# A change to a kernel

A Trainium2 kernel in Tile. Each change is traced through the code before it is run; then its result is given, and at the end why.

## The inputs

From the reference program:

~~~python
kernel_name = 'mk_seq_postln_d2_jaxref_r8_47fc44'
~~~

The reference program's inputs, by name, type and shape:

~~~text
L0_attn_hidden_states: float32 [4, 256, 256]
L0_attn_Wq: float32 [3072, 256]
L0_attn_Wk: float32 [3072, 256]
L0_attn_Wv: float32 [2048, 256]
L0_attn_Wo: float32 [256, 2048]
L0_ffn_W1: float32 [1024, 256]
L0_ffn_W2: float32 [256, 1024]
L0_ffn_W3: float32 [1024, 256]
L1_attn_norm1_w: float32 [256]
L1_attn_wq: float32 [256, 128]
L1_attn_wk: float32 [256, 128]
L1_attn_wv: float32 [256, 256]
L1_attn_w_ig: float32 [256, 8]
L1_attn_b_ig: float32 [8]
L1_attn_w_fg: float32 [256, 8]
L1_attn_b_fg: float32 [8]
L1_attn_w_og: float32 [256, 256]
L1_attn_mh_w: float32 [256]
L1_attn_w_out: float32 [256, 256]
L1_attn_norm2_w: float32 [256]
L1_attn_w_gate: float32 [256, 1024]
L1_attn_w_up: float32 [256, 1024]
L1_attn_w_down: float32 [1024, 256]
L1_ffn_w_gate: int8 [256, 1024]
L1_ffn_w_up: int8 [256, 1024]
L1_ffn_w_down: int8 [1024, 256]
L1_ffn_s_gate: float32 [1024]
L1_ffn_s_up: float32 [1024]
L1_ffn_s_down: float32 [256]
~~~

## The kernel

This version passes the check below. Parts that the changes do not touch are left out, as marked.

~~~python
import contextlib
import itertools
import math
from contextlib import ExitStack
import concourse.bass as bass
import concourse.tile as tile
from concourse import mybir
from concourse._compat import with_exitstack
F32 = mybir.dt.float32
I32 = mybir.dt.int32
F32R = mybir.dt.float32r
AF = mybir.ActivationFunctionType
ALU = mybir.AluOpType
AX = mybir.AxisListType
P = 128
B, S, D = 4, 256, 256
NT = B * S
NJ = NT // P
KC = D // P
H0, DN, DR = 16, 128, 64
NPAIR = H0 // 2
FF = 1024
NH = FF // P
HALF = NT // 2
NJH = HALF // P
H1, DQK, DV1 = 8, 16, 32
HG = H1 // 2
CAP = 15.0
LN_EPS = 1e-5
RMS_EPS = 1e-6
NEG = -1e30
RSQRT_MAGIC = float(0x5F3759DF)
SWAP = [i ^ 1 for i in range(32)]
@with_exitstack
def tile_two_layers(ctx: ExitStack, tc: tile.TileContext, a: dict, out: bass.AP):
    nc = tc.nc
    const = ctx.enter_context(tc.tile_pool(name="const", bufs=1))
    small = ctx.enter_context(tc.tile_pool(name="small", bufs=3))
    psum = ctx.enter_context(tc.tile_pool(name="psum", bufs=2, space=bass.MemoryType.PSUM))
    def bank(tag):
        return psum.tile([P, 512], F32, tag=tag, name=f"ps_{tag}")
    def rsqrt(v, n, scale, eps):
        ve = small.tile([P, n], F32, tag="rs_v", name="rs_v")
        nc.vector.tensor_scalar(ve, v, scale, eps, ALU.mult, ALU.add)
        sh = small.tile([P, n], I32, tag="rs_sh", name="rs_sh")
        nc.vector.tensor_single_scalar(sh, ve.bitcast(I32), 1, ALU.logical_shift_right)
        y = small.tile([P, n], F32, tag="rs_y", name="rs_y")
        nc.vector.tensor_scalar(y.bitcast(I32), sh, -1.0, RSQRT_MAGIC, ALU.mult, ALU.add)
        nc.vector.tensor_scalar_mul(ve, ve, -0.5)
        t = small.tile([P, n], F32, tag="rs_t", name="rs_t")
# ... lines 51 to 54 left out
        return y
    def mm_k(ps, lhs, rhs, n):
        for i in range(n):
            last = nc.tensor.matmul(ps, lhsT=lhs(i), rhs=rhs(i), start=(i == 0), stop=(i == n - 1))
        return last
    wts = tc.alloc_tile_pool(name="wts", bufs=1, side="right")
    attn = tc.alloc_tile_pool(name="attn", bufs=2)
    xT = attn.tile([P, KC, NT], F32, tag="xT", name="xT", bufs=1)
    zeros = lambda n: nc.const_aps.tensor(0.0, [P, n])
    ps = bank("pt")
    for _ in range(5):
        nc.tensor.matmul(ps[:, 0:256], lhsT=zeros(P), rhs=zeros(256), start=True, stop=True)
    cst = const.tile([P, 1024], F32, tag="cst", name="cst")
    def load_tables():
        for h in range(2):
            for x in range(2):
                rows = slice(h * DR + x, (h + 1) * DR, 2)
                src = a["cst"][h * DR + x * 32 : h * DR + (x + 1) * 32, 0:512]
                nc.sync.dma_start(cst[rows, 0:512], src)
    def load_pair(p):
        w = attn.tile([P, KC, 3 * 384], F32, tag="w", name="w_qkv", bufs=2)
        if p == 0:
# ... lines 77 to 82 left out
            nc.sync.dma_start(cst[:, 512:1024], a["cst"][:, 640:1152])
        else:
            nc.sync.dma_start(w[:, :, 0:1024], a["w_qkv"][p])
        wr = attn.tile([P, KC, 2, P], F32, tag="wr", name="w_rot")
# ... lines 87 to 93 left out
    def load_output(p):
        wo = attn.tile([P, 2, D], F32, tag="wo", name="w_o")
        nc.sync.dma_start(wo, a["w_o"][p])
        return wo
# ... lines 98 to 100 left out
    nc.sync.dma_start(xT[:, :, HALF:], a["xT"][:, :, HALF:])
    w_os = {0: load_output(0)}
    cos, sin = cst[:, 0:256], cst[:, 256:512]
    had = cst[:, 512:640]
    mask = cst[:, 640:768]
    ident = cst[:, 896:1024]
    acc = [wts.tile([P, NJH, D], F32, tag=f"acc{n}", name=f"acc{n}") for n in range(2)]
    for n in range(2):
        nc.sync.dma_start(acc[n], a["x"][:, n * NJH : (n + 1) * NJH, :])
    weights[1], w_os[1] = load_pair(1), load_output(1)
    def ff_weight(name, engine=nc.sync, dtype=F32):
        tiled = [P, NH, D] if name in ("w2", "w_down", "q_down") else [P, KC, FF]
        t = wts.tile(tiled, dtype, tag="ff", name=name, bufs=7)
        src = a[name]
        engine.dma_start(t, src.bitcast(mybir.dt.int8) if src.dtype == I32 else src)
        return t
    xsum = wts.tile([P, 2, 4, S], F32, tag="ff", name="xsum", bufs=7)
    wsums = [wts.tile([P, 4, 4 * P], F32, tag="ff", name=f"wsum{k}", bufs=7) for k in range(2)]
    w2b = wts.tile([P, NH, D], F32, tag="ff", name="w2b", bufs=7)
    w2, w1, w3 = (ff_weight(k) for k in ("w2", "w1", "w3"))
    QSCALE = 1.0 / math.sqrt(DN)
    RSCALE = 1.0 / math.sqrt(DR)
    rotated = {}
    QB, XB = P // 32, S // 32
    nothing = lambda: None
    def projections(h):
        p, n = divmod(h, 2)
        w, wr = weights[p]
        qn = attn.tile([P, 2, HALF], F32, tag="qn", name="qn")
        kn = attn.tile([P, 2, HALF], F32, tag="kn", name="kn")
        qr = attn.tile([P, HALF], F32, tag="qr", name="qr")
        kr = attn.tile([P, HALF], F32, tag="kr", name="kr")
        v = attn.tile([P, NJH, 2 * P], F32, tag="v", name="v")
        def product(wcols):
            ps = bank("mm")
            mm_k(ps, wcols, lambda i: xT[:, i, n * HALF : (n + 1) * HALF], KC)
            return ps
        def rope(k, scale, dst):
            ps = product(lambda i: wr[:, i, k, :])
            raw = attn.tile([P, HALF], F32, tag="raw", name="rope_raw", bufs=3)
            nc.scalar.mul(raw, ps, scale)
            swp = attn.tile([P, HALF], F32, tag="swp", name="rope_swp", bufs=3)
            nc.vector.stream_shuffle(swp, raw, SWAP)
            by_b = lambda t: t.rearrange("p (b s) -> p b s", s=S)
            cs, sn = (t.unsqueeze(1).to_broadcast([P, 2, S]) for t in (cos, sin))
            nc.gpsimd.tensor_tensor(by_b(raw), by_b(raw), cs, ALU.mult)
            nc.gpsimd.tensor_tensor(by_b(swp), by_b(swp), sn, ALU.mult)
            rotated[h] = nc.gpsimd.tensor_tensor(dst, raw, swp, ALU.add)
        def nope_q2():
            ps = [bank("mm") for _ in range(2)]
            for i in range(KC):
                for e in range(2):
                    nc.tensor.matmul(
                        ps[e], lhsT=w[:, i, e * P : (e + 1) * P], rhs=xT[:, i, n * HALF : (n + 1) * HALF],
                        start=(i == 0), stop=(i == KC - 1),
                    )
            for e in range(2):
                nc.scalar.mul(qn[:, e, :], ps[e], QSCALE)
        def nope_q(e):
            ps = product(lambda i: w[:, i, e * P : (e + 1) * P])
            return nc.scalar.mul(qn[:, e, :], ps, QSCALE)
        def nope_k(e):
            ps = product(lambda i: w[:, i, 384 + e * P : 384 + (e + 1) * P])
            return nc.scalar.copy(kn[:, e, :], ps)
        def values(jj):
            ps = bank("mm")
            for t in range(2):
                j = n * NJH + 2 * jj + t
                mm_k(
                    ps[:, t * 256 : (t + 1) * 256],
                    lambda i: xT[:, i, j * P : (j + 1) * P],
                    lambda i: w[:, i, 768:1024],
                    KC,
                )
            return nc.vector.tensor_copy(
                v[:, 2 * jj : 2 * jj + 2, :], ps.rearrange("p (t d) -> p t d", t=2)
            )
        units = [lambda: rope(0, RSCALE, qr), lambda: rope(1, 1.0, kr)]
        units += [lambda e=e: nope_q(e) for e in range(2)] if h else [nope_q2, nothing]
        units += [lambda e=e: nope_k(e) for e in range(2)]
        units += [lambda jj=jj: values(jj) for jj in range(2)]
        return (qn, kn, qr, kr, v), units
    def input_sums(n):
        tok = lambda b: slice((2 * n + b) * S, (2 * n + b + 1) * S)
        one, two, three, four = (xsum[:, n, m, :] for m in range(4))
        nc.vector.tensor_tensor(one, xT[:, 0, tok(1)], xT[:, 0, tok(0)], ALU.subtract)
        nc.vector.tensor_tensor(two, xT[:, 1, tok(1)], one, ALU.subtract)
        nc.vector.tensor_tensor(three, xT[:, 1, tok(1)], xT[:, 0, tok(1)], ALU.subtract)
        return nc.vector.tensor_tensor(four, xT[:, 1, tok(0)], two, ALU.subtract)
    def weight_sums(p):
        w, wr = weights[p]
        sums = wsums[p % 2]
        plain = lambda i, c: w[:, i, :].rearrange("p (g c x) -> p g c x", g=3, c=3)[:, :, c, :]
        rot = lambda i, c: wr[:, i, c, :]
        for at, three in (
            (lambda m: sums[:, m, 0:384].rearrange("p (g x) -> p g x", g=3), plain),
            (lambda m: sums[:, m, 384:512], rot),
        ):
            nc.vector.tensor_tensor(at(0), three(0, 1), three(1, 1), ALU.add)
            nc.vector.tensor_tensor(at(1), at(0), three(0, 0), ALU.subtract)
            nc.vector.tensor_tensor(at(2), three(0, 0), three(0, 1), ALU.subtract)
            nc.vector.tensor_tensor(at(3), three(1, 0), at(1), ALU.subtract)
    def fast_projections(h):
        p, n = divmod(h, 2)
        w, wr = weights[p]
        qn = attn.tile([P, 2, HALF], F32, tag="qn", name="qn")
        kn = attn.tile([P, 2, HALF], F32, tag="kn", name="kn")
        qr = attn.tile([P, HALF], F32, tag="qr", name="qr")
        kr = attn.tile([P, HALF], F32, tag="kr", name="kr")
        v = attn.tile([P, NJH, 2 * P], F32, tag="v", name="v")
        batch = lambda b: slice(b * S, (b + 1) * S)
        raw = []
        def rotary(c, b):
            if not raw:
                raw.extend(attn.tile([P, HALF], F32, tag="raw", name="rope_raw", bufs=3) for _ in range(2))
            return raw[c][:, batch(b)]
        def turn(c):
            swp = attn.tile([P, HALF], F32, tag="swp", name="rope_swp", bufs=3)
            with tc.issue_after(settled["softmax"].ins):
                nc.vector.stream_shuffle(swp, raw[c], SWAP)
            by_b = lambda t: t.rearrange("p (b s) -> p b s", s=S)
            cs, sn = (t.unsqueeze(1).to_broadcast([P, 2, S]) for t in (cos, sin))
            nc.gpsimd.tensor_tensor(by_b(raw[c]), by_b(raw[c]), cs, ALU.mult)
            nc.gpsimd.tensor_tensor(by_b(swp), by_b(swp), sn, ALU.mult)
            rotated[h] = nc.gpsimd.tensor_tensor((qr, kr)[c], raw[c], swp, ALU.add)
        def group(which):
            at = (0, 384, 768, None)[which]
            if which == 3:
                block = lambda c, i: wr[:, i, c, :]
            else:
                block = lambda c, i: w[:, i, at + c * P : at + (c + 1) * P]
            dst = (
                lambda c, b: qn[:, c, batch(b)],
# ... lines 234 to 239 left out
        def factors(g, m):
            which, block = g[0], g[1]
            tok = lambda i, b: xT[:, i, (2 * n + b) * S : (2 * n + b + 1) * S]
            s = lambda k: wsums[p % 2][:, k - 1, which * P : (which + 1) * P]
            t = lambda k: xsum[:, n, k - 1, :]
            return {
                1: lambda: (block(0, 0), tok(0, 0)),
                2: lambda: (block(0, 1), tok(1, 0)),
                3: lambda: (s(4), tok(1, 1)),
                4: lambda: (block(1, 1), t(4)),
                5: lambda: (s(1), t(1)),
                6: lambda: (s(2), t(2)),
                7: lambda: (s(3), t(3)),
            }[m]()
        def pair_of_groups(tag, which):
            groups = [group(x) for x in which]
            found = {}
            def products(name, m, start):
                if start and name not in found:
                    found[name] = bank(tag)
                ps = found[name]
                for k, g in enumerate(groups):
                    wt, x = factors(g, m)
                    if g[0] == 2:
                        for j in range(2):
                            nc.tensor.matmul(
                                ps[:, k * S + j * P : k * S + (j + 1) * P],
                                lhsT=x[:, j * P : (j + 1) * P], rhs=wt,
                                start=(start and not k and not j), stop=True, skip_group_check=True,
                            )
                    else:
                        nc.tensor.matmul(
                            ps[:, k * S : (k + 1) * S], lhsT=wt, rhs=x,
                            start=(start and not k), stop=True, skip_group_check=True,
                        )
            def seen(name, k, g):
                ps = found[name][:, k * S : (k + 1) * S]
                return ps.rearrange("p (j d) -> p j d", j=2) if g[0] == 2 else ps
            def copy(c, b):
                for k, g in enumerate(groups):
                    scale = g[3][c]
                    if scale == 1.0:
                        last = nc.scalar.copy(g[2](c, b), seen("x", k, g))
                    else:
                        last = nc.scalar.mul(g[2](c, b), seen("x", k, g), scale)
                return last
            def add(c, b):
                for k, g in enumerate(groups):
                    scale, to = g[3][c], g[2](c, b)
                    if scale == 1.0:
                        last = nc.vector.tensor_tensor(to, seen("y", k, g), to, ALU.add)
                    else:
                        last = nc.vector.scalar_tensor_tensor(
                            to, seen("y", k, g), scale, to, ALU.mult, ALU.add
                        )
                return last
            def first():
                products("x", 1, True)
                return copy(0, 0)
            def second():
                products("y", 2, True)
                return add(0, 0)
            def sixth():
                products("x", 6, False)
                return copy(1, 0)
            def seventh():
                products("y", 7, True)
            def fifth():
                products("x", 5, False)
                last = copy(1, 1)
                add(1, 1)
                return last
            def third():
                products("x", 3, False)
                last = copy(0, 1)
                if 3 in which:
                    turn(0)
                return last
            def fourth():
                products("y", 4, False)
                add(1, 0)
                if 3 in which:
                    turn(1)
# ... lines 323 to 326 left out
    def scores(t, batches):
        qn, kn, qr, kr, _ = t
        ps = {bb: [bank(("sc", "pt")[bb]) for _ in range(2)] for bb in batches}
        queries = lambda bb, qt: slice(bb * S + qt * P, bb * S + (qt + 1) * P)
        keys = lambda bb: slice(bb * S, (bb + 1) * S)
        for bb in batches:
            for e in range(2):
                for qt in range(2):
                    nc.tensor.matmul(
                        ps[bb][e][:, qt * S : (qt + 1) * S],
                        lhsT=qn[:, e, queries(bb, qt)], rhs=kn[:, e, keys(bb)],
                        start=(qt == 0), stop=False, skip_group_check=True,
                    )
        for bb in batches:
            for qt in range(2):
                for e in range(2):
                    rows = slice(e * DR, (e + 1) * DR)
                    nc.tensor.matmul(
                        ps[bb][e][:, qt * S : (qt + 1) * S],
                        lhsT=qr[rows, queries(bb, qt)], rhs=kr[rows, keys(bb)],
                        start=False, stop=(qt == 1), skip_group_check=True,
                    )
        return ps
    def maxima(ps):
        nmax = small.tile([P, 2], F32, tag="nmax", name="nmax", bufs=5)
        nc.vector.tensor_reduce(
            nmax, ps.rearrange("p (t k) -> p t k", t=2), AX.X, ALU.max, negate=True
        )
        return nmax
    def exponentials(ps, nmax):
        pr = attn.tile([P, 2, S], F32, tag="pr", name="pr", bufs=5)
        rsum = small.tile([P, 2], F32, tag="rsum", name="rsum", bufs=5)
        for qt in range(2):
            nc.scalar.activation(
                pr[:, qt, :], ps[:, qt * S : (qt + 1) * S], AF.Exp,
                bias=nmax[:, qt : qt + 1], accum_out=rsum[:, qt : qt + 1],
            )
        return pr, rsum
    def normalized(pr, rsum):
        rinv = small.tile([P, 2], F32, tag="rinv", name="rinv")
        nc.vector.reciprocal(rinv, rsum)
        for qt in range(2):
            nc.vector.tensor_scalar(
                pr[:, qt, :], pr[:, qt, :], rinv[:, qt : qt + 1], None, ALU.mult
            )
        return pr
    def block_transposed(pr, e, cross):
        return nc.vector.transpose(cross[:, :, e], pr.rearrange("p t (x i) -> p x t i", i=32))
    def spread(cross):
        prT = attn.tile([P, 2, 2, QB, 2, 2, 32], F32, tag="prT", name="prT")
        for c in range(QB):
            for r in range(QB):
                nc.sync.dma_start(
                    prT[32 * r : 32 * r + 32, :, :, c],
                    cross[32 * c : 32 * c + 32, :, r : XB : QB],
                )
        return {
            bb: [lambda kt, bb=bb, e=e: prT[:, bb, kt, :, e].rearrange("p c t q -> p t c q") for e in range(2)]
            for bb in range(2)
        }
    def crossing():
        return attn.tile([P, 2, XB, 2, 2, 32], F32, tag="cross", name="cross")
    def transposed_probs(pr):
        ps = bank("pt")
        for kt in range(2):
            for qt in range(2):
                nc.tensor.transpose(
                    ps[:, kt * S + qt * P : kt * S + (qt + 1) * P],
                    pr[:, qt, kt * P : (kt + 1) * P],
                    ident,
                )
        prT = attn.tile([P, 2, S], F32, tag="raw", name="prT_pe", bufs=3)
        nc.scalar.copy(prT, ps.rearrange("p (t q) -> p t q", t=2))
        return lambda kt: prT[:, kt, :]
    def weighted(t, bb, e, probs, po):
        mm_k(
            po[:, e * S : (e + 1) * S],
            lambda i: t[4][:, 2 * bb + i, e * P : (e + 1) * P],
            probs,
            2,
        )
    def output_product(h, bb, po):
        oT = attn.tile([P, 2, S], F32, tag="oT", name="oT")
        nc.scalar.copy(oT, po.rearrange("p (e s) -> p e s", e=2))
        p, n = divmod(h, 2)
        def halves():
            ps = bank("mm")
            for t in range(2):
                mm_k(
                    ps[:, t * D : (t + 1) * D],
                    lambda i: oT[:, i, t * P : (t + 1) * P],
                    lambda i: w_os[p][:, i, :],
                    2,
                )
                if not t:
                    yield
            rows = acc[n][:, 2 * bb : 2 * bb + 2, :]
            yield nc.vector.tensor_tensor(rows, ps.rearrange("p (t d) -> p t d", t=2), rows, ALU.add)
        steps = halves()
        return lambda: next(steps, None)
    settled = {}
    behind = lambda ins: tc.issue_after(ins.ins)
    def first_block(t, units):
        u = iter(units)
        unit = lambda: next(u, nothing)()
        ps = scores(t, (0, 1))
        crossed = crossing()
        def finish(bb, e, found):
            return block_transposed(normalized(*found), e, crossed[:, bb])
        top = [maxima(ps[0][e]) for e in range(2)]
        for e in range(2):
            done = finish(0, e, exponentials(ps[0][e], top[e]))
            evicted = unit()
        with behind(done):
            top = [maxima(ps[1][e]) for e in range(2)]
        with behind(evicted):
            found = [exponentials(ps[1][e], top[e]) for e in range(2)]
        unit()
        unit()
        for e in range(2):
            done = finish(1, e, found[e])
        with behind(done):
            for n in range(2):
                settled["block"] = input_sums(n)
        return spread(crossed)
    ORDER = "A1 A2 V00 A6 V01 A7 A5 B1 B2 A3 A4 B6 B7 V10 B5 V11 O0 B3 O0 B4 O1 O1".split()
    ORDER1 = "A1 A2 B1 B2 A6 A7 B6 B7 A5 B5 V00 A3 V01 A4 B3 B4 V10 V11 O0 O0 O1 O1".split()
    def fast_block(h, t, probs, prev, steps):
        ps = scores(t, (0, 1))
        crossed = crossing()
        po, outs, last = {}, {}, {}
        top = [maxima(ps[bb][e]) for bb in range(2) for e in range(2)]
        found = [exponentials(ps[0][0], top[0])]
        def finish(k):
            bb, e = divmod(k, 2)
            return block_transposed(normalized(*found[k]), e, crossed[:, bb])
        finish(0)
        for step in ORDER1 if h == 1 else ORDER:
            if step[0] == "V":
                bb, e = int(step[1]), int(step[2])
                if not e:
                    po[bb] = bank("ot")
                weighted(prev, bb, e, probs[bb][e], po[bb])
                if e:
                    outs[bb] = output_product(h - 1, bb, po[bb])
            elif step[0] == "O":
                settled["block"] = outs[int(step[1])]()
            else:
                last[step] = steps[step]()
            if step == "A1":
                found.append(exponentials(ps[0][1], top[1]))
            elif step == "A2":
                with behind(last["A2"]):
                    finish(1)
                with behind(last["A1"]):
                    found.append(exponentials(ps[1][0], top[2]))
            elif step == "A6":
                with behind(last["A6"]):
                    found.append(exponentials(ps[1][1], top[3]))
            elif step == "A7":
                finish(2)
            if step in ("A5", "B2") and "A5" in last and "B2" in last:
                with behind(last["B2"]):
                    settled["softmax"] = finish(3)
                out = spread(crossed)
        return out
    NB = 2 * NPAIR
    tiles, units = projections(0)
    after_it, more = projections(1)
    for u in units[2:6] + units[0:2] + units[6:] + more[0:4]:
        u()
    units = more[4:]
    probs, prev = None, None
    for h in range(NB - 1):
        for p in range(1, NPAIR):
            if h == max(1, 2 * p - 2):
                with tc.issue_after(settled["block"].ins):
                    weight_sums(p)
        probs = fast_block(h, tiles, probs, prev, units) if h else first_block(tiles, units)
        if h % 2 == 0:
            if 0 < h < NB - 2:
                w_os[h // 2 + 1] = load_output(h // 2 + 1)
            if h // 2 + 2 < NPAIR:
                weights[h // 2 + 2] = load_pair(h // 2 + 2)
        prev, tiles = tiles, after_it
        if h + 2 < NB:
            after_it, units = fast_projections(h + 2)
    ps = {}
    prs = {}
    rest = []
    for bb in range(2):
        ps.update(scores(tiles, (bb,)))
        top = [maxima(ps[bb][e]) for e in range(2)]
        prs[bb] = [normalized(*exponentials(ps[bb][e], top[e])) for e in range(2)]
        po = bank("ot")
        for e in range(2):
            weighted(prev, bb, e, probs[bb][e], po)
        rest.append(output_product(NB - 2, bb, po))
    for f in rest:
        f()
        f()
    src, dst = w2, w2b
    with tc.issue_after(rotated[6].ins):
        for h in (1, 2, 4):
            pairs = [(c, c + h) for c in range(NH) if not c & h]
            for lo, hi in pairs:
                nc.gpsimd.tensor_tensor(dst[:, lo, :], src[:, lo, :], src[:, hi, :], ALU.add)
# ... lines 534 to 536 left out
    for c in range(NH // 2):
        ps = bank("sc")
        nc.tensor.matmul(
            ps, lhsT=had, rhs=src[:, 2 * c : 2 * c + 2, :].rearrange("p c d -> p (c d)"),
            start=True, stop=True,
        )
        nc.scalar.mul(
# ... lines 544 to 547 left out
    for bb in range(2):
        po = bank("ot")
        for e, got in enumerate([transposed_probs(pr) for pr in prs[bb]]):
            weighted(tiles, bb, e, got, po)
        rest.append(output_product(NB - 1, bb, po))
    for f in rest:
        f()
        f()
    attn.release()
    late = ctx.enter_context(tc.tile_pool(name="late", bufs=1))
    work = ctx.enter_context(tc.tile_pool(name="work", bufs=2))
    mix = tc.alloc_tile_pool(name="mix", bufs=1, side="right")
    dram = ctx.enter_context(tc.tile_pool(name="dram", bufs=1, space=bass.MemoryType.DRAM))
    halves = range(2)
    turns = {"d": itertools.cycle(("mm", "sc")), "m": itertools.cycle(("pt", "ot"))}
    def bank(tag):
        return psum.tile([P, 512], F32, tag=next(turns[tag]), name=f"ps_{tag}")
    def load(name, shape):
        t = late.tile(list(shape), F32, tag=name, name=name)
        nc.sync.dma_start(t, a[name])
        return t
    w_if = late.tile([P, KC, 64], F32, tag="w_if", name="w_if")
    nc.gpsimd.memset(w_if, 0.0)
    nc.sync.dma_start(w_if[:, :, 0:40], a["w_if"])
    b_if = late.tile([P, 1], F32, tag="b_if", name="b_if")
    nc.gpsimd.memset(b_if, 0.0)
    for bb in range(2):
# ... lines 575 to 579 left out
    w_qk = late.tile([P, KC, 2, P], F32, tag="w_qk", name="w_qk")
# ... lines 581 to 589 left out
    s_down = late.tile([P, D], F32, tag="s_down", name="s_down")
    nc.sync.dma_start(s_down, a["s_down"].partition_broadcast(P))
    xb = [work.tile([P, NJH, D], F32, tag=f"xb{n}", name=f"xb{n}", bufs=1) for n in halves]
    xs = [work.tile([P, NJH, D], F32, tag=f"xs{n}", name=f"xs{n}", bufs=1) for n in halves]
    hos = xs
    def feature_major(n):
        return work.tile([P, KC, HALF], F32, tag="fm", name=f"fm{n}")
    def hidden(n, pool):
        return pool.tile([P, NH, HALF], F32, tag="hT", name=f"hT{n}")
    def statistics(rows, mv):
        st = small.tile([P, 6], F32, tag="ln_st", name="ln_st")
        nc.vector.bn_stats(st, rows)
        nc.vector.bn_aggr(mv, st)
    def layernorm(src, dst, nj=NJH):
        mv = small.tile([P, nj, 2], F32, tag="ln_mv", name="ln_mv")
        for j in range(nj):
            statistics(src[:, j, :], mv[:, j, :])
        rstd = rsqrt(mv[:, :, 1], nj, 1.0, LN_EPS)
        for j in range(nj):
            nc.vector.tensor_scalar(
                dst[:, j, :], src[:, j, :], mv[:, j, 0:1], rstd[:, j : j + 1],
                ALU.subtract, ALU.mult,
            )
    def rmsnorm(src, dst):
        ss = small.tile([P, NJH], F32, tag="rms_ss", name="rms_ss")
        for j in range(NJH):
            junk = work.tile([P, D], F32, tag="junk", name="junk")
            nc.scalar.activation(junk, src[:, j, :], AF.Square, accum_out=ss[:, j : j + 1])
        rstd = rsqrt(ss, NJH, 1.0 / D, RMS_EPS)
        for j in range(NJH):
            nc.vector.tensor_scalar(
                dst[:, j, :], src[:, j, :], rstd[:, j : j + 1], None, ALU.mult
            )
    def transposed(src, dst, tag, weight=None):
        for c in range(KC):
            pt = bank(tag)
            for j in range(NJH):
                nc.tensor.transpose(
                    pt[:, j * P : (j + 1) * P], src[:, j, c * P : (c + 1) * P], ident
                )
            if weight is None:
                evicted = nc.scalar.copy(dst[:, c, :], pt)
            else:
                evicted = nc.vector.tensor_scalar(dst[:, c, :], pt, weight[:, c : c + 1], None, ALU.mult)
        return evicted
    evictions = []
    chained = []
    def glu(xT, wg, wu, hT, tag):
        for c in range(NH):
            cols = slice(c * P, (c + 1) * P)
            pg, pu = bank(tag), bank(tag)
            mm_k(pg, lambda i: wg[:, i, cols], lambda i: xT[:, i, :], KC)
            yield 1.7
            mm_k(pu, lambda i: wu[:, i, cols], lambda i: xT[:, i, :], KC)
            g = work.tile([P, HALF], F32, tag="glu_g", name="glu_g")
            evictions.append(nc.scalar.activation(g, pg, AF.Tanh, scale=0.5))
            nc.vector.scalar_tensor_tensor(g, g, 1.0, pg, ALU.add, ALU.mult)
            nc.vector.tensor_tensor(hT[:, c, :], pu, g, ALU.mult)
            yield 1.7
    def down(hT, wd, j, tag, rows):
        po = bank(tag)[:, :D]
        for i in range(NH):
            nc.tensor.matmul(
                po, lhsT=hT[:, i, j * P : (j + 1) * P], rhs=wd[:, i, :], start=(i == 0), stop=(i == NH - 1)
            )
            if i == NH // 2 - 1:
                yield 1.7
        with tc.issue_after(chained[-1].ins) if chained else contextlib.nullcontext():
            nc.vector.scalar_tensor_tensor(rows, po, 0.5, rows, ALU.mult, ALU.add)
        yield 1.7
    def ffn0(n, tag):
        fm, hT = feature_major(n), hidden(n, hid)
        layernorm(acc[n], acc[n])
        yield 0.0
        transposed(acc[n], fm, tag)
        yield 0.9
        yield from glu(fm, w1, w3, hT, tag)
        for j in range(NJH):
            yield from down(hT, w2h, j, tag, acc[n][:, j, :])
        layernorm(acc[n], xb[n])
    def ffn1(n, tag):
        h2 = work.tile([P, NJH, D], F32, tag="hin", name=f"h2_{n}")
# ... lines 672 to 674 left out
        evicted = transposed(h2, fm, tag, vecs[:, 4:6])
        with tc.issue_after(evicted.ins):
            for j in range(NJH):
                nc.vector.tensor_tensor(xs[n][:, j, :], acc[n][:, j, :], xb[n][:, j, :], ALU.add)
        yield 0.9
        yield from glu(fm, w_gate, w_up, hT, tag)
        for j in range(NJH):
            yield from down(hT, w_down, j, tag, xs[n][:, j, :])
            if j % 2:
                layernorm(xs[n][:, j - 1 : j + 1], xb[n][:, j - 1 : j + 1], 2)
    ones = mix.tile([2 * 32, S], F32, tag="ones", name="ones")
    nc.gpsimd.memset(ones, 1.0)
    bias = mix.tile([P, 1], F32, tag="bias", name="bias")
    nc.scalar.mul(bias, b_if, 1.0 / CAP)
    DV = DV1 + 1
    HV = H1 * DV
    own = mix.tile([P, H1], F32, tag="own", name="own")
    nc.vector.tensor_reduce(own, ident.rearrange("p (h d) -> p h d", h=H1), AX.X, ALU.add)
    pick = mix.tile([P, 2], F32, tag="pick", name="pick")
    nc.vector.tensor_reduce(pick, own.rearrange("p (g two) -> p two g", two=2), AX.X, ALU.add)
    def mlstm_in(n, t):
        hin = work.tile([P, NJH, D], F32, tag="hin", name=f"hin{n}")
# ... lines 697 to 702 left out
        for i in range(KC):
            for g in range(2):
                for bb in range(2):
                    at = 64 * g + 32 * bb
                    gated = nc.tensor.matmul(
                        pg[at : at + 32, 0:S], lhsT=w_if[:, i, 32 * g : 32 * g + 32],
                        rhs=fm[:, i, bb * S : (bb + 1) * S], start=(i == 0), stop=(i == KC - 1),
                        skip_group_check=True,
                    )
        gt = mix.tile([P, S], F32, tag="gt", name="gt")
        nc.scalar.activation(gt, pg[:, 0:S], AF.Tanh, bias=bias, scale=1.0 / CAP)
        gates(n, t, gt)
        for bb in range(2):
            distances(t, bb)
        yield 0.0
        pq, pk = bank("m"), bank("m")
        with tc.issue_after(gated.ins):
            mm_k(pq, lambda i: w_qk[:, i, 0, :], lambda i: fm[:, i, :], KC)
            mm_k(pk, lambda i: w_qk[:, i, 1, :], lambda i: fm[:, i, :], KC)
        qT = mix.tile([P, HALF], F32, tag="qT", name=f"qT{n}")
        nc.scalar.mul(qT, pq, 1.0 / math.sqrt(DQK))
        kT = mix.tile([P, 2, HALF], F32, tag="kT", name=f"kT{n}")
        for odd in range(2):
            nc.vector.tensor_scalar(kT[:, odd, :], pk, pick[:, odd : odd + 1], None, ALU.mult)
        va = mix.tile([P, NJH, H1, DV], F32, tag="va", name=f"va{n}")
        nc.gpsimd.memset(va[:, :, :, DV1], 1.0)
        sig = mix.tile([P, NJH, D], F32, tag="sig", name=f"sig{n}")
        t.update(va=va, sig=sig, qT=qT, kT=kT)
        for j in range(NJH):
            if j == NJH - 1:
                by_token(n, t)
                keys_by_token(n, t, fm)
            pv = bank("m")
            mm_k(pv, lambda i: fm[:, i, j * P : (j + 1) * P], lambda i: w_vo[:, i, :], KC)
            nc.scalar.copy(va[:, j, :, 0:DV1], pv[:, 0:D].rearrange("p (h d) -> p h d", h=H1))
            nc.scalar.activation(sig[:, j, :], pv[:, D:], AF.Tanh, scale=0.5)
        decays(t, 0, 0)
    def keys_by_token(n, t, fm):
        pt = bank("m")
        for bb in range(2):
            mm_k(
                pt[:, bb * P : (bb + 1) * P],
                lambda i: fm[:, i, bb * S : bb * S + P],
# ... lines 746 to 748 left out
        ks = mix.tile([P, 2, H1, DQK], F32, tag="ks", name=f"ks{n}")
        for bb in range(2):
# ... lines 751 to 756 left out
    def gates(n, t, gt):
        rows = mix.tile([64, 3, S], F32, tag="rows", name="rows")
        g, em, fac = rows[:, 0, :], rows[:, 1, :], rows[:, 2, :]
        lsp = mix.tile([64, S], F32, tag="lsp", name="lsp")
        fcum = mix.tile([64, S], F32, tag="fcum", name="fcum")
        gmax = mix.tile([64, S], F32, tag="gmax", name="gmax")
        neg = mix.tile([64, 1], F32, tag="neg", name="neg", bufs=2)
# ... lines 764 to 768 left out
        far = dram.tile([2, H1, S], F32, tag=f"far{n}", name=f"far{n}")
        for bb in range(2):
            nc.sync.dma_start(far[bb], gmax[32 * bb : 32 * bb + H1, :])
        t["far"] = far
        last = gmax[:, P - 1 : P]
        nc.vector.tensor_scalar_mul(neg, last, -1.0)
        nc.vector.tensor_tensor(lsp, fcum, gmax, ALU.add)
        nc.scalar.activation(fac[:, 0:P], g[:, 0:P], AF.Exp, bias=neg)
        nc.scalar.activation(fac[:, P:S], gmax[:, P:S], AF.Exp, bias=last, scale=-1.0)
        nc.scalar.activation(em, lsp, AF.Exp, scale=-1.0)
        t["rows"] = rows
    def by_token(n, t):
        pt = bank("m")
        for c in range(2):
            for k in range(3):
                at = (3 * c + k) * 64
                nc.tensor.transpose(
                    pt[:, at : at + 64], t["rows"][:, k, c * P : (c + 1) * P], ident[:64, :64]
                )
        tok = mix.tile([P, 2, 3, 64], F32, tag="tok", name=f"tok{n}")
        nc.vector.tensor_copy(tok, pt[:, 0:384].rearrange("p (c k r) -> p c k r", c=2, k=3))
        t["tok"] = tok
    def between(t, bb):
        ps = bank("m")
        nc.tensor.matmul(
            ps[:, :HV], lhsT=t["ks"][:, bb].rearrange("p h d -> p (h d)"),
            rhs=t["va"][:, 2 * bb].rearrange("p h d -> p (h d)"), start=True, stop=True,
        )
        state = mix.tile([P, HV], F32, tag="state", name="state", bufs=2)
# ... lines 798 to 802 left out
        po = bank("m")
        second = slice(bb * S + P, (bb + 1) * S)
        nc.tensor.matmul(po[:, :HV], lhsT=t["qT"][:, second], rhs=state, start=True, stop=True)
        part = mix.tile([P, H1, DV], F32, tag="part", name="part", bufs=2)
        scale = t["tok"][:, 1, 2, 32 * bb : 32 * bb + H1]
# ... lines 808 to 813 left out
    def distances(t, bb):
        ex = mix.tile([P, H1, 2, P], F32, tag="ex", name="ex", bufs=2)
# ... lines 816 to 826 left out
    def decays(t, bb, half):
        ex = t["ex", bb]
        with tc.issue_after(evictions[-1].ins):
            for h in range(half * HG, (half + 1) * HG):
                for c in range(2):
                    at = 32 * bb + h
                    nc.scalar.activation(
                        ex[:, h, c, :], ex[:, h, c, :], AF.Exp, bias=t["tok"][:, c, 0, at : at + 1]
                    )
    def within(t, bb):
        ps = [bank("m") for _ in range(HG)]
        for odd in range(2):
            for c in range(2):
                for r in range(HG):
                    rows = slice(32 * r, 32 * r + 32)
                    tok = slice(bb * S + c * P, bb * S + (c + 1) * P)
                    nc.tensor.matmul(
                        ps[r][:, (2 * odd + c) * P : (2 * odd + c + 1) * P],
                        lhsT=t["kT"][rows, odd, tok], rhs=t["qT"][rows, tok],
                        start=True, stop=True,
                    )
        for r in range(HG):
# ... lines 849 to 852 left out
    def attend(t, bb, half, hv):
        ph = bank("m")
        for c in range(2):
            for x in range(HG):
                nc.tensor.matmul(
                    ph[:, (c * HG + x) * DV : (c * HG + x + 1) * DV],
                    lhsT=t["ex", bb][:, half * HG + x, c, :], rhs=t["va"][:, 2 * bb + c, half * HG + x, :],
                    start=True, stop=True,
                )
        heads = slice(half * HG, (half + 1) * HG)
# ... lines 863 to 866 left out
    def head_norm(n, t, bb, hv):
        den = small.tile([P, 2, H1], F32, tag="den", name="den")
# ... lines 869 to 872 left out
        hh = mix.tile([P, 2, H1, DV1], F32, tag="hh", name="hh", bufs=2)
# ... lines 874 to 878 left out
        ms = small.tile([P, 2 * H1], F32, tag="ms", name="ms")
# ... lines 880 to 888 left out
    def run(stream):
        for _ in stream:
            pass
    def take(count, stream):
        return itertools.islice(stream, count)
    def mlstm(n):
# ... lines 895 to 897 left out
        for k, _ in enumerate(zip(*carried)):
            yield 1.7
            if not k:
                decays(t, 0, 1)
        for bb in range(2):
            hv = mix.tile([P, 2, H1, DV], F32, tag="hv", name="hv", bufs=2)
            within(t, bb)
            if not bb:
                decays(t, 1, 0)
            yield 3.4
            for half in range(2):
                attend(t, bb, half, hv)
            if not bb:
                decays(t, 1, 1)
                yield 1.7
            chained.append(head_norm(n, t, bb, hv))
        yield 9.0
        fm = feature_major(n)
        transposed(hos[n], fm, "m", vecs[:, 2:4])
        yield 1.7
        for j in range(NJH):
            po = bank("m")[:, :D]
            mm_k(po, lambda i: fm[:, i, j * P : (j + 1) * P], lambda i: w_out[:, i, :], KC)
            nc.vector.tensor_tensor(acc[n][:, j, :], po, xb[n][:, j, :], ALU.add)
    def rest(engine, v, hi, lo):
        engine.tensor_tensor(lo, v, hi.bitcast(F32), ALU.subtract)
    def mm_parts(ps, terms):
        for k, (lhs, rhs) in enumerate(terms):
            nc.tensor.matmul(ps, lhsT=lhs, rhs=rhs, start=(k == 0), stop=(k == len(terms) - 1))
    out_v = out.rearrange("b (t p) d -> p b t d", p=P)
    def rows_of(t, b):
        return t[b // 2][:, 2 * (b % 2) : 2 * (b % 2) + 2, :]
    def ffn2_in(n):
        x = split.tile([P, 2, KC, HALF], F32R, tag="qx", name="qx")
        for c in range(KC):
            pt = bank("d")
            for j in range(NJH):
                nc.tensor.transpose(
                    pt[:, j * P : (j + 1) * P], xb[n][:, j, c * P : (c + 1) * P], ident
                )
            nc.scalar.copy(x[:, 0, c], pt)
            rest(nc.vector, pt, x[:, 0, c], x[:, 1, c])
        return x
    rooted = []
    def ffn2_up(x, hT, last=False):
        for c in range(NH):
# ... lines 944 to 947 left out
            g = split.tile([P, HALF], F32, tag="gq", name="gq", bufs=4)
# ... lines 949 to 952 left out
            copied = nc.scalar.copy(hT[:, 0, c, :], g)
            rest(nc.vector if c % 2 or last and c >= NH // 2 else nc.gpsimd, g, hT[:, 0, c, :], hT[:, 1, c, :])
            if last and c == NH - 1:
                with tc.issue_after(copied.ins):
                    rooted.append(
                        nc.scalar.activation(small.tile([P, 1], F32, tag="junk1", name="junk1"), eps, AF.Sqrt)
                    )
            yield 1.8
    def ffn2_sums(b, hT):
        po = [bank("m")[:, :D] for _ in range(2)]
        at = b % 2 * S
        for j, blocks in ((0, range(0, NH - 1)), (1, range(0, NH // 2)), (0, (NH - 1,)), (1, range(NH // 2, NH))):
            for i in blocks:
                for k in range(2):
                    nc.tensor.matmul(
                        po[j], lhsT=hT[:, k, i, at + j * P : at + (j + 1) * P], rhs=q_down[:, i, :],
                        start=(i == 0 and k == 0), stop=(i == NH - 1 and k == 1),
                    )
        return po
    def ffn2_rows(b, po):
        xd, xe = rows_of(xb, b), rows_of(xs, b)
        mv = small.tile([P, 2, 2], F32, tag="out_mv", name="out_mv", bufs=3)
        for j in range(2):
            nc.vector.tensor_tensor(xe[:, j, :], po[j], s_down, ALU.mult)
            nc.vector.tensor_tensor(xe[:, j, :], xe[:, j, :], xd[:, j, :], ALU.add)
            statistics(xe[:, j, :], mv[:, j, :])
        return xe, mv
    eps = late.tile([P, 1], F32, tag="eps", name="eps")
    nc.gpsimd.memset(eps, LN_EPS)
    def root_rsqrt(v):
        root = small.tile([P, 2], F32, tag="rs_v", name="root")
        with tc.issue_after(rooted[0].ins):
            nc.scalar.activation(root, v, AF.Sqrt, bias=eps)
        ve = small.tile([P, 2], F32, tag="rs_sh", name="ve")
        nc.vector.tensor_scalar(ve, v, LN_EPS, -0.5, ALU.add, ALU.mult)
        y = small.tile([P, 2], F32, tag="rs_y", name="rstd")
        nc.vector.reciprocal(y, root)
        t = small.tile([P, 2], F32, tag="rs_t", name="rs_t")
# ... lines 991 to 994 left out
    def ffn2_down(b, po, end=False):
        xe, mv = ffn2_rows(b, po)
        rstd = root_rsqrt(mv[:, :, 1])
        shift = small.tile([P, 1], F32, tag="shift", name="shift")
        nc.vector.scalar_tensor_tensor(shift, mv[:, 0, 0:1], -1.0, rstd[:, 0:1], ALU.mult, ALU.mult)
        for j in (1, 0):
            if not j:
                nc.scalar.activation(xe[:, j, :], xe[:, j, :], AF.Identity, bias=shift, scale=rstd[:, j : j + 1])
            else:
                nc.vector.tensor_scalar(
                    xe[:, j, :], xe[:, j, :], mv[:, j, 0:1], rstd[:, j : j + 1], ALU.subtract, ALU.mult
                )
            if end:
                (nc.sync if j else nc.scalar).dma_start(out_v[:, b, j : j + 1], xe[:, j : j + 1])
        if not end:
            nc.sync.dma_start(out_v[:, b], xe)
    def merge(first, other):
        owed = 0.0
        for wait in first:
            owed += wait
            while owed > 0:
                took = next(other, None)
                if took is None:
                    break
                owed -= took
    def after(wait, stream):
        yield wait
        for _ in stream:
            yield 0.0
    def chain(*streams):
        for s in streams:
            yield from s
    hid = tc.alloc_tile_pool(name="hid", bufs=2)
# ... lines 1028 to 1041 left out
    split = tc.alloc_tile_pool(name="split", bufs=2, side="right")
    hts = [split.tile([P, 2, NH, HALF], F32R, tag="qh", name="qh0", bufs=1)]
    one = ffn1(1, "m")
    merge(chain(take(1, one), [6.0]), left)
    run(left)
    run(take(1 + 2 * NH + 2 * NJH - 3, one))
    x = ffn2_in(0)
    run(one)
    hid.release()
    end = tc.alloc_tile_pool(name="end", bufs=1)
    hts.append(end.tile([P, 2, NH, HALF], F32R, tag="qh1", name="qh1"))
# ... lines 1053 to 1055 left out
    run(first)
    second = ffn2_up(x, hts[1], last=True)
    run(take(4, second))
    po = ffn2_sums(0, hts[0])
# ... lines 1060 to 1066 left out
def _chunks(a):
    import numpy as np
    return np.ascontiguousarray(a.reshape(-1, P, a.shape[1]).transpose(1, 0, 2))
# ... lines 1070 to 1087 left out
def _layout(i):
    import numpy as np
    x = i["L0_attn_hidden_states"].reshape(NT, D)
    wq, wk, wv, wo = (i[f"L0_attn_W{c}"] for c in "qkvo")
    n0 = H0 * DN
    pairs = []
    for p in range(NPAIR):
        plain, rot = slice(p * 2 * DN, (p + 1) * 2 * DN), slice(n0 + p * 2 * DR, n0 + (p + 1) * 2 * DR)
        pairs.append(_chunks(np.concatenate([wq[plain], wq[rot], wk[plain], wk[rot], wv[plain]]).T))
    g = lambda k: i[f"L1_attn_{k}"]
    heads = np.zeros((2, D, H1, 32), np.float32)
# ... lines 1099 to 1130 left out
def kernel(**inputs):
# ... lines 1132 to 1137 left out
    for name, v in laid.items():
        v = np.ascontiguousarray(v)
        arrays[f"in_{name}"] = v
        aps[name] = nc.dram_tensor(f"in_{name}", v.shape, mybir.dt.from_np(v.dtype), kind="ExternalInput").ap()
    out = nc.dram_tensor("out", (B, S, D), F32, kind="ExternalOutput").ap()
    with tile.TileContext(nc) as tc:
        tile_two_layers(tc, aps, out)
    r = run_bass_kernel_spmd(nc, [arrays], core_ids=[0])
    return r.results[0]["out"]
~~~

## The check

Each version is built for the chip and then run in the instruction-level simulator with its race detector on. The run must end, and the outputs must be finite and agree with the reference within bounds. A version can fail by a data race, a semaphore race, a deadlock, NaN or inf, wrong values, a read of memory that it has not written, or a refusal by the build. The simulator fills memory that was never written with NaN and refuses most reads of bytes that still belong to an earlier tile. Tile gives a tile its slot at its first write; tiles of one tag take their slots in the order in which the code first writes them, while other ready work may be reordered; a deadlock over slots is found when the kernel is built.

## Change 1, to the kernel above

~~~diff
--- before.py
+++ after.py
@@ -130,7 +130,7 @@
         kn = attn.tile([P, 2, HALF], F32, tag="kn", name="kn")
         qr = attn.tile([P, HALF], F32, tag="qr", name="qr")
         kr = attn.tile([P, HALF], F32, tag="kr", name="kr")
-        v = attn.tile([P, NJH, 2 * P], F32, tag="v", name="v")
+        v = attn.tile([P, NJH, 2 * P], F32, tag="v", name="v", bufs=3)
         def product(wcols):
             ps = bank("mm")
             mm_k(ps, wcols, lambda i: xT[:, i, n * HALF : (n + 1) * HALF], KC)
@@ -180,6 +180,10 @@
         units += [lambda e=e: nope_k(e) for e in range(2)]
         units += [lambda jj=jj: values(jj) for jj in range(2)]
         return (qn, kn, qr, kr, v), units
+    turn_of = []
+    def in_turn(emit):
+        with tc.issue_after(turn_of[-1].ins) if turn_of else contextlib.nullcontext():
+            turn_of.append(emit())
     def input_sums(n):
         tok = lambda b: slice((2 * n + b) * S, (2 * n + b + 1) * S)
         one, two, three, four = (xsum[:, n, m, :] for m in range(4))
@@ -207,7 +211,7 @@
         kn = attn.tile([P, 2, HALF], F32, tag="kn", name="kn")
         qr = attn.tile([P, HALF], F32, tag="qr", name="qr")
         kr = attn.tile([P, HALF], F32, tag="kr", name="kr")
-        v = attn.tile([P, NJH, 2 * P], F32, tag="v", name="v")
+        v = attn.tile([P, NJH, 2 * P], F32, tag="v", name="v", bufs=3)
         batch = lambda b: slice(b * S, (b + 1) * S)
         raw = []
         def rotary(c, b):
@@ -262,15 +266,19 @@
                     wt, x = factors(g, m)
                     if g[0] == 2:
                         for j in range(2):
-                            nc.tensor.matmul(
-                                ps[:, k * S + j * P : k * S + (j + 1) * P],
-                                lhsT=x[:, j * P : (j + 1) * P], rhs=wt,
-                                start=(start and not k and not j), stop=True, skip_group_check=True,
+                            in_turn(
+                                lambda: nc.tensor.matmul(
+                                    ps[:, k * S + j * P : k * S + (j + 1) * P],
+                                    lhsT=x[:, j * P : (j + 1) * P], rhs=wt,
+                                    start=(start and not k and not j), stop=True, skip_group_check=True,
+                                )
                             )
                     else:
-                        nc.tensor.matmul(
-                            ps[:, k * S : (k + 1) * S], lhsT=wt, rhs=x,
-                            start=(start and not k), stop=True, skip_group_check=True,
+                        in_turn(
+                            lambda: nc.tensor.matmul(
+                                ps[:, k * S : (k + 1) * S], lhsT=wt, rhs=x,
+                                start=(start and not k), stop=True, skip_group_check=True,
+                            )
                         )
             def seen(name, k, g):
                 ps = found[name][:, k * S : (k + 1) * S]
@@ -399,11 +407,13 @@
         nc.scalar.copy(prT, ps.rearrange("p (t q) -> p t q", t=2))
         return lambda kt: prT[:, kt, :]
     def weighted(t, bb, e, probs, po):
-        mm_k(
-            po[:, e * S : (e + 1) * S],
-            lambda i: t[4][:, 2 * bb + i, e * P : (e + 1) * P],
-            probs,
-            2,
+        in_turn(
+            lambda: mm_k(
+                po[:, e * S : (e + 1) * S],
+                lambda i: t[4][:, 2 * bb + i, e * P : (e + 1) * P],
+                probs,
+                2,
+            )
         )
     def output_product(h, bb, po):
         oT = attn.tile([P, 2, S], F32, tag="oT", name="oT")
@@ -412,11 +422,13 @@
         def halves():
             ps = bank("mm")
             for t in range(2):
-                mm_k(
-                    ps[:, t * D : (t + 1) * D],
-                    lambda i: oT[:, i, t * P : (t + 1) * P],
-                    lambda i: w_os[p][:, i, :],
-                    2,
+                in_turn(
+                    lambda: mm_k(
+                        ps[:, t * D : (t + 1) * D],
+                        lambda i: oT[:, i, t * P : (t + 1) * P],
+                        lambda i: w_os[p][:, i, :],
+                        2,
+                    )
                 )
                 if not t:
                     yield
@@ -474,7 +486,8 @@
             else:
                 last[step] = steps[step]()
             if step == "A1":
-                found.append(exponentials(ps[0][1], top[1]))
+                with behind(last["A1"]):
+                    found.append(exponentials(ps[0][1], top[1]))
             elif step == "A2":
                 with behind(last["A2"]):
                     finish(1)
~~~

### Trace

1. The diff, hunk by hunk.
- Hunk 1: in `projections`, tag "v" of pool `attn` goes from the pool's 2 slots to `bufs=3`.
- Hunk 2: new list `turn_of` and helper `in_turn`, which wraps `emit()` in `tc.issue_after(turn_of[-1].ins)`.
- Hunk 3: the same `bufs=3` for tag "v" in `fast_projections`.
- Hunk 4: the matmuls of `products` (banks `found["x"]`, `found["y"]`) go through `in_turn`.
- Hunk 5: `mm_k` in `weighted` (tag "ot") goes through `in_turn`.
- Hunk 6: `mm_k` in `halves` (tag "mm") goes through `in_turn`.
- Hunk 7: the Exp of `ps[0][1]` is issued behind `last["A1"]`.

2. Do the two "v" declarations agree? Both carry `bufs=3` and shape `[P, NJH, 2 * P]`. The writers and the reader `t[4][:, 2 * bb + i, ...]` are unchanged. In `fast_block(h)`, `prev` is block h-1's v, `tiles` is block h's, and the steps write block h+1's. With 2 slots the write for h+1 waited for V11 to release h-1's slot. With 3 slots it does not wait, so a dependency is removed and none added.

3. Does the third slot fit in SBUF? One v slot is 4 × 256 × 4 = 4096 bytes per partition. The pools live during attention, in bytes per partition:
- `const`: cst 4096.
- `attn`: xT 8192; w 2 × 9216 = 18432; wr 2 × 2048 = 4096; wo 4096; qn 8192; kn 8192; qr 4096; kr 4096; v 8192; raw 3 × 2048 = 6144; swp 6144; pr 5 × 2048 = 10240; prT 2·2·4·2·2·32·4 = 8192, × 2 = 16384; cross 2·8·2·2·32·4 = 8192, × 2 = 16384; oT 4096. Sum 126976.
- `wts`: acc 2 × 4096 = 8192; ff 7 × 8192 = 57344. Sum 65536.

The total is 4096 + 126976 + 65536 = 196608 (192 KiB), and 200704 (196 KiB) after the change. `small` holds tiles of at most 16 floats per partition. About 15 printed tags of 3 to 5 slots, a few dozen bytes each, come to a few KiB at most. The Trainium skill's page "SBUF — State Buffer" gives about 208 KiB usable per partition on trn2, so about 12,100 bytes remain before `small`. Tiles in the left-out lines of `load_pair` cannot be counted. `attn.release()` comes before the later pools are opened, so the growth does not reach them.

4. Do the lambdas bind the right loop values? `in_turn` calls `emit()` at once, inside the same trip. For `g[0] == 2`, k=0: j=0 writes columns 0:128 with `start=True` when `start` holds, and j=1 writes 128:256 with start False. For k=1 the columns are 256:512 with start False. In `halves`, t=0 is emitted before the `yield` and t=1 after it, each with its own t. Operands and flags equal the old ones.

5. Does `.ins` exist on what is stored? `mm_k` ends in `return last`, the final matmul's handle, and `gated.ins` in `mlstm_in` takes `.ins` from a matmul handle. `last["A1"]` is stored by `last[step] = steps[step]()` in the same trip, before the `if step == "A1"` test. The passing code later calls `behind(last["A1"])` in the "A2" branch, so that entry holds an instruction. The mapping from step names to functions lies in lines 323 to 326, which are left out. The first call meets an empty `turn_of` and takes `nullcontext()`.

6. Can the new TensorE chain form a cycle? Every edge runs from an instruction to one written earlier in the code, as do all data edges, so these alone are acyclic. A cycle needs a slot wait whose release depends on a later-written instruction in the chain. PSUM has tags mm, pt, sc, ot with 2 slots each, 8 banks. The tags passed to `pair_of_groups` are left out; each pair holds two banks, x and y. The chained allocations by trip:
- h=1, ORDER1: A1 A2 B1 B2 … B5, V00 (po[0], "ot"), A3, V01, A4, B3, B4, V10 (po[1]), V11, O0, O0, O1, O1.
- h=2 to 14, ORDER: A1 A2 V00 A6 V01 A7 A5 B1 B2 A3 A4 B6 B7 V10 B5 V11 O0 B3 O0 B4 O1 O1.

In ORDER, pair A's banks are live from A1 to A4, pair B's from B1 to B4, po[0] from V00 to its copy at V01, po[1] from V10 to V11, and the "mm" banks from the first O0 on. The places where a chained first write could wait on a later-written reader:
- O0 before B3: this fails only if pair B held both "mm" slots. Then O0's bank could not be written until B3 released one. The first O0 sits after A4, where A's banks are free, and B1 sits after the finish of `ps[1][0]`. Tiles of a tag get slots in code order, and in the passing version the order of first writes on each tag is the same.
- V00 inside A's span: po[0] takes an "ot" slot whose last holder is the previous block's po, read at the earlier V01.
- ORDER1 differs in that it places V00 after A5 and B5, and V10 after A4 and B4. po[0] is read at V01 before V10, so the two po tiles never need more than the tag's slots, even if a pair shares the tag.

The printed lines show no allocation that needs a reader written after it. The unseen tags leave this step partly open.

7. Do SBUF slot waits meet the chain? qn, kn, qr, kr of block h+1 reuse block h-1's slots, last read by `scores` of the previous trip. `oT` has 2 slots: oT of V01 follows the oT read in the previous block's O0. `wo` for pair h//2+1 is loaded after `fast_block(h)`, whose O steps read `w_os[(h-1)//2]`. At h=2, w_os[2] takes w_os[0]'s slot, last read by the O steps of h=2. Each release is written before the waiting write.

8. The tail after the loop. `weighted(prev, bb, e, …)` for bb=0 and 1 takes two "ot" banks, then `rest` runs O0 O0 O1 O1 in code order. Unless `rest` is emptied before the last loop, it still holds the finished generators there, where `next(steps, None)` emits nothing. The PE transposes and the `had` matmuls stay outside the chain and precede their chained readers in code.

9. Does the chain harm PSUM accumulation? Within a bank the writes keep code order. A `start=True` from `weighted` or `halves` clears only its own bank. The Trainium skill's page "PSUM — Partial Sum Buffer" states that matmuls start and complete in program order and that the cleared region is the output's bank. At t=1 the start clears the bits of the t=0 half, whose group is finished and whose data stays.

10. Hunk 7 on ScalarE. The Exp of `ps[0][1]` is written right after step A1 and now queues behind its last instruction. That instruction depends on A1's matmuls and their bank. If the bank were one held by `ps[0][1]`, a cycle would close. The passing code, however, puts the Exp of `ps[1][0]` behind `last["A1"]`. A bank tagged "sc" for x would wait on `ps[0][0]`, whose Exp is written before the loop. A "pt" bank would wait on `ps[1][0]` and would already deadlock. Neither case involves `ps[0][1]`. The pr and rsum tags have 5 slots for 4 tiles per block.

11. Weighing. No data edge is removed, and no operand or value changes. Space stands at 200704 bytes plus `small` against about 212992. The riskiest new element is the chained first write of `ps = bank("mm")` at O0 ahead of B3, closed as far as the printed lines go by ORDER placing it after A4. A slot deadlock at build ranks first among the remaining risks, and lack of space second. The forecast is a pass.

Verdict before the run: it passes the check (chance of passing: 80 in 100).

### Result

The version passed the check. It also gave the right result on a Trainium2 chip.

## Why change 1 passed

A near version deadlocked:

~~~text
DeadlockException: Deadlock detected!
Tile w_o_726 (needed by I-727, InstDMACopy from kernel.py::96) is waiting for a slot of tag 'wo' of pool 'attn' (bufs=2); all of that tag's slots are held by w_o_111, w_o_98.
Tile v_330 (needed by I-407, InstTensorCopy from kernel.py::290) is waiting for a slot of tag 'v' (without tag= or offset=, a tile's tag is its name) of pool 'attn' (bufs=2); all of that tag's slots are held by v_127, v_132.
Tile ps_sc_539 (needed by I-543, InstMatmult from kernel.py::343) is waiting for a slot of tag 'sc' of pool 'psum' (bufs=2); all of that tag's slots are held by ps_sc_402, ps_sc_408.
[cut]
~~~

From that version to this one:

~~~diff
--- before.py
+++ after.py
@@ -131,5 +131,5 @@
         qr = attn.tile([P, HALF], F32, tag="qr", name="qr")
         kr = attn.tile([P, HALF], F32, tag="kr", name="kr")
-        v = attn.tile([P, NJH, 2 * P], F32, tag="v", name="v")
+        v = attn.tile([P, NJH, 2 * P], F32, tag="v", name="v", bufs=3)
         def product(wcols):
             ps = bank("mm")
@@ -212,5 +212,5 @@
         qr = attn.tile([P, HALF], F32, tag="qr", name="qr")
         kr = attn.tile([P, HALF], F32, tag="kr", name="kr")
-        v = attn.tile([P, NJH, 2 * P], F32, tag="v", name="v")
+        v = attn.tile([P, NJH, 2 * P], F32, tag="v", name="v", bufs=3)
         batch = lambda b: slice(b * S, (b + 1) * S)
         raw = []
@@ -487,5 +487,6 @@
                 last[step] = steps[step]()
             if step == "A1":
-                found.append(exponentials(ps[0][1], top[1]))
+                with behind(last["A1"]):
+                    found.append(exponentials(ps[0][1], top[1]))
             elif step == "A2":
                 with behind(last["A2"]):
~~~

The weak place is tag "v" meeting the new `in_turn` chain. In `fast_block` at h=1 three v tiles are live: block 0's (`prev`), block 1's, and block 2's, first written by `copy(0, 0)`.

The message shows `v_330`, needed by I-407, waiting with `bufs=2` on `v_127` and `v_132`, likely blocks 0 and 1. I-407 is likely `nc.scalar.copy(g[2](c, b), seen("x", k, g))`. Block 0's slot is freed only after V11 reads `t[4]`. ORDER1 writes V11 after every A and B step, and `in_turn` queues it behind them. One of them, `products("x", 6, False)`, writes the bank that the waiting copy must read first. The cycle is copy, v slot, V11, that matmul, copy. The "sc" and "wo" waits likely follow from it.

The rule comes from the message and the code: a first write waits for a slot, so its releasing reader must not be queued behind work that needs that write.

`tag="v", name="v", bufs=3` closes it. The other differing lines only put an Exp behind `last["A1"]`; they add an order and remove none, so they cannot break this cycle. Block 2 takes the third slot, and block h+1 reuses block h-2's slot, released at V11 of the previous trip. The original kernel had 2 slots but no `in_turn`, so `weighted` was free to issue ahead of the stalled matmuls.

The trace in hindsight. The forecast was right, but for an incomplete reason. Step 2 held the deciding fact, the wait on V11 removed by the third slot, yet never tied it to the chain; step 7 skipped "v", and step 11 named O0 as riskiest.

Step 6 is false in "even if a pair shares the tag": a pair holds 2 banks, so po[0] would be a third tile on 2 slots, with V00 chained ahead of A3.

Step 3's sums recount correctly: 126976, 196608, 200704. Steps 5, 6 and 10 rested on left-out step names or tags; step 8's "finished generators" was a guess. Step 8 also gives the `had` matmuls "chained readers", but the printed matmuls that read `w2h`, in `down`, are not in the chain. Step 11's ground that O0 comes after A4 frees only pair A's banks; pair B's stay live until B4, so it does not close the case of pair B on "mm". The pass settles the doubts on space and on a slot deadlock.

To carry over. When a change forces code order on an engine with `tc.issue_after`, list each tag whose slot is released by a reader written after the waiting first write, SBUF tags included. Count the tiles live at once against `bufs`.
